# A change to a kernel

A Trainium2 kernel in raw Bass. Each change is traced through the code before it is run; then its result is given, and at the end why.

## The inputs

From the reference program:

~~~python
kernel_name = 'mk_seq_postln_d1_jaxref_r4_c0cd9e'
~~~

The reference program's inputs, by name, type and shape:

~~~text
L0_attn_x: float32 [8, 512, 256]
L0_attn_w_qkv: float32 [768, 256]
L0_attn_w_proj: float32 [256, 256]
L0_attn_q_norm_w: float32 [16]
L0_attn_k_norm_w: float32 [16]
L0_ffn_norm_weight: float32 [256]
L0_ffn_router_w: float32 [8, 256]
L0_ffn_sw1: float32 [256, 1024]
L0_ffn_sb1: float32 [1024]
L0_ffn_sw2: float32 [1024, 256]
L0_ffn_sb2: float32 [256]
L0_ffn_ew1: float32 [8, 256, 1024]
L0_ffn_eb1: float32 [8, 1024]
L0_ffn_ew2: float32 [8, 1024, 256]
L0_ffn_eb2: float32 [8, 256]
~~~

## The kernel

This version passes the check below. Parts that the changes do not touch are left out, as marked.

~~~python
from contextlib import ExitStack
import numpy as np
import concourse.bass as bass
from concourse import mybir
ALU = mybir.AluOpType
ACT = mybir.ActivationFunctionType
AX = mybir.AxisListType
F32 = mybir.dt.float32
F16 = mybir.dt.float16
BF16 = mybir.dt.bfloat16
I32 = mybir.dt.int32
U32 = mybir.dt.uint32
P = 128
NB, T, D = 8, 512, 256
NH, HD = 16, 16
NT = T // P
DC = D // P
NTOK = NB * T
# ... lines 19 to 21 left out
LN_EPS = 1e-5
FFN_EPS = 1e-8
ATT_SCALE = HD ** -0.5
WS = 16.0
# ... lines 26 to 31 left out
TT = 256
REGION = NTOK + TT
TOPK = 2
N_SHARED = NTOK // TT
N_EARLY = 6
N_LATE = N_SHARED - N_EARLY
N_ROUTED = (TOPK * NTOK) // TT + NE - 1
N_TILES = N_ROUTED + N_LATE
# ... lines 40 to 46 left out
SPARE = NE * REGION
N_ROWS = SPARE + (NE - 1) * TT
# ... lines 49 to 84 left out
UNITS = tuple(range(NPOS))
# ... lines 86 to 102 left out
CHUNKS = tuple(range(4 * LATE_E)) + tuple(range(4 * NE, N_CHUNKS))
# ... lines 104 to 107 left out
def early_order():
    pieces = [("H", 0, 0), ("H", 0, 1)]
    for m in range(1, N_EARLY):
        pieces += [("H", m, 0), ("H", m, 1), ("O", m - 1, 0), ("O", m - 1, 1)]
    return pieces + [("O", N_EARLY - 1, 0), ("O", N_EARLY - 1, 1)]
EARLY = tuple(zip(EARLY_AT, early_order()))
assert len(EARLY_AT) == 4 * N_EARLY and list(EARLY_AT) == sorted(EARLY_AT) and N_EARLY % 2 == 0
def early_due(g):
    return [piece for at, piece in EARLY if at == g]
DEEP = 6
SPREAD = ("E0", "L0 E1", "L1 E2", "L2 E3", "L3 E4", "L4 E5", "L5", "L6", "L7", "L8 L9")
assert len(SPREAD) == N_LATE
JOBS = [(int(j[1:]), None) if j[0] == "E" else (N_EARLY + int(j[1:]), N_ROUTED + int(j[1:]))
        for step in SPREAD for j in step.split()]
assert sorted(t for t, _ in JOBS) == list(range(N_SHARED))
def jobs_of(i):
    k = i - N_ROUTED
    lo = sum(len(step.split()) for step in SPREAD[:k])
# ... lines 126 to 131 stand in the diff
    return P if isinstance(h, int) and N_FULL <= 2 * h + par < N_ROUTED else TT
def landed(n):
    if not isinstance(n, int):
        return n * 32
    return 32 * min(n, N_FULL // 2) + 16 * max(n - N_FULL // 2, 0)
BANKS = {
    "ma": (("qk", QK), ("tq", TR), ("v", V)),
# ... lines 139 to 142 left out
def bank_order():
    nth = {}
    for bank, kinds in BANKS.items():
        jobs = sorted((NPOS * c + off, name, c, i) for name, offsets in kinds
                      for i, off in enumerate(offsets) if off is not None for c in range(NB))
# ... lines 148 to 152 left out
def program(nc, a, S, keep):
    with ExitStack() as ctx:
        def sb(name, shape, dt):
            return ctx.enter_context(nc.sbuf_tensor(name, shape, dt))
        def ps(name, cols):
            return ctx.enter_context(nc.psum_tensor(name, [P, cols], F32))
# ... lines 159 to 197 left out
        mhalf = keep["mhalf"]
# ... lines 199 to 232 left out
    with ExitStack() as ctx:
        def sb(name, shape, dt):
            return ctx.enter_context(nc.sbuf_tensor(name, shape, dt))
        def ps(name, cols):
            return ctx.enter_context(nc.psum_tensor(name, [P, cols], F32))
# ... lines 238 to 244 left out
        with ExitStack() as once:
            def scratch(name, shape, dt):
                return once.enter_context(nc.sbuf_tensor(name, shape, dt))
# ... lines 248 to 275 left out
        acc = [final(1).rearrange("p (j d) -> p j d", j=2) for _ in range(DEEP)]
        res = [final(1).rearrange("p (j d) -> p j d", j=2) for _ in range(DEEP)]
        ob = [final(1).rearrange("p (j d) -> p j d", j=2) for _ in range(DEEP)]
        st = sb("st", [P, DEEP, 2, 6], F32)
        mean_var = sb("mean_var", [P, DEEP, 2, 2], F32)
        var_eps = sb("var_eps", [P, DEEP, 2], F32)
        rstd = sb("rstd_f", [P, DEEP, 2], F32)
        shift = sb("shift_f", [P, DEEP, 2], F32)
        mean_neg = sb("mean_neg_f", [P, DEEP, 2], F32)
# ... lines 285 to 287 left out
        ybank = [ps(f"yb{i}", 512) for i in range(2)]
# ... lines 289 to 315 left out
        with nc.Block() as block:
            @block.sync
            def _(sp):
# ... lines 319 to 396 left out
                for e in range(NE):
                    row = sp.value_load(keep["ends"][0:1, e:e + 1], min_val=0, max_val=SPARE - TT)
                    sp.dma_start(a["xg_rows"][bass.ds(row, TT), :].rearrange("(j p) d -> p j d", p=P),
# ... lines 400 to 407 left out
                for par in range(2):
                    row = sp.value_load(tab[0:1, 1, par:par + 1], min_val=0, max_val=N_ROWS - TT)
                    sp.dma_start(xg[:, par, :, :], a["xg_rows"][bass.ds(row, TT), :].rearrange("(p j) d -> p j d", j=2)
# ... lines 411 to 418 left out
                def rest(s):
                    return a["resid"][s * TT:(s + 1) * TT, :].rearrange("(j p) d -> p j d", p=P)
                sp.wait_ge(S("y_ready"), N_EARLY)
                for u in range(2):
                    sp.wait_ge(S(f"y_stored{u}"), 16 * (N_EARLY // 2))
                for k in range(N_LATE):
                    if k >= 2:
                        sp.wait_ge(S(f"pre_stored{k % 2}"), 16 * (k // 2))
                    sp.dma_start(rs[:, k % 2], rest(N_EARLY + k)).then_inc(S(f"pre_in{k % 2}"), 16)
                    if k >= 1:
                        sp.wait_ge(S("pre_added"), k)
                        sp.dma_start(rest(N_EARLY + k - 1), rs[:, (k - 1) % 2]).then_inc(S(f"pre_stored{(k - 1) % 2}"), 16)
                sp.wait_ge(S("pre_added"), N_LATE)
                sp.dma_start(rest(N_SHARED - 1), rs[:, (N_LATE - 1) % 2]).then_inc(S(f"pre_stored{(N_LATE - 1) % 2}"), 16)
                def load_rest(n):
                    if n >= DEEP:
                        sp.wait_ge(S("routed_added"), n - DEEP + 1)
                    sp.dma_start(res[n % DEEP], rest(JOBS[n][0])).then_inc(S(f"res_in{n % DEEP}"), 16)
                def load_routed(n):
                    s = JOBS[n][0]
                    if n >= DEEP:
                        sp.wait_ge(S("routed_added"), n - DEEP + 1)
                    for k in range(TOPK):
                        row = 1 + k * NTOK + s * TT
                        sp.dma_start(yk[n % DEEP][:, k], a["y_tok"][row:row + TT, :].rearrange("(j p) d -> p j d", p=P)
                                     ).then_inc(S(f"y_in{n % DEEP}"), 16)
                def store(n):
                    s = JOBS[n][0]
                    sp.wait_ge(S("out_ready"), 2 * n + 2)
                    sp.dma_start(a["out"][s * TT:(s + 1) * TT, :].rearrange("(j p) d -> p j d", p=P), ob[n % DEEP]
                                 ).then_inc(S(f"out_stored{n % DEEP}"), 16)
                for u in range(2):
                    sp.wait_ge(S(f"pre_stored{u}"), 16 * (N_LATE // 2))
                sp.wait_ge(S("y_done"), N_EARLY + N_ROUTED)
                for n in range(DEEP):
                    load_rest(n)
                for par in range(2):
# ... lines 456 to 468 stand in the diff
                pool.memset(blank[:], 0.0).then_inc(S("tagged"), 1)
                pool.memset(mask_b[:], 0.0).then_inc(S("made"), 1)
                pool.memset(tri_h[:], 1.0).then_inc(S("made"), 1)
                pool.memset(mhalf[:], -0.5).then_inc(S("made"), 1)
                pool.iota(iota_i[:, 0, :], pattern=[[1, NE]], base=0, channel_multiplier=0).then_inc(S("made"), 1)
                pool.iota(iota_i[:, 1, :], pattern=[[REGION, NE]], base=0, channel_multiplier=0).then_inc(S("made"), 1)
                pool.memset(ones_h[:], 1.0).then_inc(S("made"), 1)
                pool.iota(io_i[:, 0:N_ROUTED], pattern=[[1, N_ROUTED]], base=0, channel_multiplier=0).then_inc(S("made"), 1)
                pool.iota(io_i[:, N_ROUTED:], pattern=[[TT, N_SHARED]], base=0, channel_multiplier=0).then_inc(S("made"), 1)
# ... lines 478 to 495 left out
                def swap(n):
# ... lines 497 to 504 left out
                    pool.tensor_tensor(r1[:, :, :, 0:hd2], q4[:, :, :, hd2:HD],
                                       stab[:, t, :, 0:hd2].unsqueeze(2).broadcast_to([P, 2, NH, hd2]),
                                       ALU.mult).then_inc(S("swap_done"), 1)
                    pool.tensor_tensor(r1[:, :, :, hd2:HD], q4[:, :, :, 0:hd2],
                                       stab[:, t, :, hd2:HD].unsqueeze(2).broadcast_to([P, 2, NH, hd2]),
                                       ALU.mult).then_inc(S("swap_done"), 1)
# ... lines 511 to 523 left out
                def norms(c, u):
# ... lines 525 to 527 left out
                    pool.tensor_tensor(v[1], v[0], mhalf[:], ALU.pow).then_inc(S("norm_steps"), 1)
                    pool.wait_ge(S("norm_steps"), 4 * k - 3)
                    pool.wait_ge(S("mean_neg"), k)
                    pool.tensor_tensor(vv[:, pair(u), 6], v[1], mv[:, pair(u), 0], ALU.mult).then_inc(S("shift_made"), 1)
                    pool.tensor_tensor(v[2], v[1], v[1], ALU.mult).then_inc(S("norm_steps"), 1)
                    pool.wait_ge(S("norm_steps"), 4 * k - 2)
                    pool.tensor_tensor(v[3], v[2], mv[:, pair(u), 1], ALU.mult).then_inc(S("norm_steps"), 1)
                    pool.wait_ge(S("norm_steps"), 4 * k - 1)
                    pool.tensor_scalar(v[4], v[3], FFN_EPS, None, ALU.add).then_inc(S("norm_steps"), 1)
                    pool.wait_ge(S("norm_steps"), 4 * k)
                    pool.tensor_tensor(v[5], v[4], mhalf[:], ALU.pow).then_inc(S("norms_ready"), 1)
                def scatter(c, t, k):
# ... lines 540 to 545 left out
                    pool.wait_ge(S("tagged"), TAGGED.index((c, t, k)) + 5)
# ... lines 547 to 555 left out
                def step(g):
# ... lines 557 to 568 left out
                    for kind, m, q in early_due(g - 1):
                        if kind == "H" and q == 1:
# ... lines 571 to 573 left out
                            pool.tensor_tensor(rs[:, m % 2], rs[:, m % 2], b2s[:].unsqueeze(1).broadcast_to([P, 2, D]),
                                               ALU.add).then_inc(S("e_biased"), 1)
                steps(step)
                def known(h, i):
                    par, slot = i % 2, i % 4
# ... lines 579 to 582 left out
                    pool.tensor_tensor(dest_f[:, par, 0:nj], xg[:, par, 0:nj, 2 * D], xg[:, par, 0:nj, 2 * D + 1], ALU.add
                                       ).then_inc(S("dest_known"), 1)
                    wait_apart(pool, S, "dest_known", h * 4 + 2 * par + 1)
                    pool.tensor_copy(dest[:, slot, 0:nj], dest_f[:, par, 0:nj]).then_inc(S("dest_known"), 1)
                def scatter_output(h, i):
                    par, slot = i % 2, i % 4
# ... lines 589 to 591 left out
                    wait_apart(pool, S, "y_ready", h * 2 + (N_EARLY + par + 1))
                    for j in range(rows_of(h, par) // P):
                        pool.indirect_dma_start(a["y_tok"], bass.IndirectOffsetOnAxis(ap=dest[:, slot, j:j + 1], axis=0),
                                                yb[:, par, j, :], None).then_inc(S(f"y_scattered{par}"), 16)
                def pre_add(k, count):
                    pool.wait_ge(S(f"pre_in{k % 2}"), count)
                    pool.tensor_tensor(rs[:, k % 2], rs[:, k % 2], b2s[:].unsqueeze(1).broadcast_to([P, 2, D]),
                                       ALU.add).then_inc(S("pre_added"), 1)
                def root(n):
                    slot = n % DEEP
                    pool.wait_ge(S("f_var"), 2 * n + 2)
                    pool.tensor_tensor(rstd[:, slot, :], var_eps[:, slot, :], mhalf[:], ALU.pow).then_inc(S("f_rstd"), 1)
                    pool.wait_ge(S("f_rstd"), n + 1)
                    pool.tensor_tensor(shift[:, slot, :], rstd[:, slot, :], mean_neg[:, slot, :], ALU.mult
                                       ).then_inc(S("f_shift"), 1)
# ... lines 607 to 615 left out
                        scatter_output(v * 4 + r // 2 - 2, r + 4)
                        if r % 4 == 3:
                            pre_add(r // 4 + 1, (v + r // 4) * 16)
                for i in range(LOOP_END, R_LAST + 1):
                    if i + 2 <= R_LAST:
                        known((i + 2) // 2, i + 2)
                    scatter_output(i // 2, i)
# ... lines 623 to 630 stand in the diff
                w = 3 * D
                act.wait_ge(S("wqkv_in"), 16)
                act.activation(wqkv[:, 0, :, :], stage[:, :, 0:w], ACT.Copy, scale=WS).then_inc(S("w_hi"), 1)
                act.wait_ge(S("xT_loaded"), 16)
                act.activation(xTh[:, 0, 0, :, :], xTf[:, :, :], ACT.Copy).then_inc(S("xT_hi"), 1)
                act.wait_ge(S("wproj_in"), 32)
                act.activation(wproj[:, 0, :, :], stage[:, :, w:w + D], ACT.Copy, scale=WS).then_inc(S("w_hi"), 1)
# ... lines 638 to 640 left out
                def exps(b, p):
# ... lines 642 to 647 left out
                    slot = slots[p % 2]
                    r = slice(2 * (u // 2), 2 * (u // 2) + 2)
                    if u in (0, 2):
                        dst, src = pp[:, r, 0:512], slot[:, :].rearrange("p (x q) -> p x q", x=2)
                    elif u in (1, 3):
                        dst, src = pp[:, r, 512:1024], slot[:, :].rearrange("p (x q) -> p x q", x=2)
                    else:
                        dst = pp[:, :, 1024:PW].rearrange("p (i x) q -> p i x q", x=2)
                        src = slot[:, :].rearrange("p (x i q) -> p i x q", x=2, i=2)
# ... lines 657 to 670 left out
                def roots(c, u):
                    k = 2 * c + u + 1
                    act.wait_ge(S("ss_done"), 2 * k)
                    flat = [x[:, pair(u), :].rearrange("p t h -> p (t h)") for x in (ssq, ms, lnv, ry)]
                    act.activation(flat[1], flat[0], ACT.Identity, bias=eps[:, 0:1], scale=1.0 / (HD * WS * WS)
                                   ).then_inc(S("ms_ready"), 1)
                    act.wait_ge(S("ms_ready"), k)
                    act.activation(flat[2], flat[1], ACT.Ln).then_inc(S("ln_done"), 1)
                    act.wait_ge(S("ln_done"), k)
                    act.activation(flat[3], flat[2], ACT.Exp, scale=-0.5).then_inc(S("ry_ready"), 1)
# ... lines 681 to 684 left out
                def early_rest(m):
                    act.wait_ge(S(f"x1_stored{m % 2}"), 16 * (m // 2 + 1))
                    act.dma_start(rs[:, m % 2], a["resid"][m * TT:(m + 1) * TT, :].rearrange("(j p) d -> p j d", p=P)
                                  ).then_inc(S(f"e_res_in{m % 2}"), 16)
                def early_hidden(m, q):
# ... lines 690 to 693 left out
                    if m >= 2:
                        act.wait_ge(S("y_done"), m - 1)
# ... lines 696 to 704 left out
                def early_step(g):
# ... lines 706 to 716 left out
                    for kind, m, q in early_due(g - 3):
                        if kind == "O" and q == 1:
                            act.wait_ge(S("y_ready"), m + 1)
# ... lines 720 to 723 left out
                def step(g):
# ... lines 725 to 737 left out
                    for c, u in due(V, g):
# ... lines 739 to 741 left out
                        act.activation(vst[:, c % 2, pair(u), :, 0:HD],
                                       ma[:, :].rearrange("p (t h d) -> p t h d", t=2, d=HD), ACT.Copy,
                                       scale=1.0 / WS).then_inc(S("ma_free"), 1)
# ... lines 745 to 764 left out
                    for k in chunk_due(g):
# ... lines 766 to 768 left out
                        act.activation(chunk_hl[:, k % 2, 0:H], chunk[k % 2], ACT.Copy, scale=WS
# ... lines 770 to 772 left out
                def load_rows(h, par):
                    row = act.value_load(tab[0:1, 1, bass.ds(h * 2 + par, 1)], min_val=0, max_val=N_ROWS - TT)
# ... lines 775 to 777 left out
                    act.dma_start(xg[:, par, 0:size // P, :],
                                  a["xg_rows"][bass.ds(row, size), :].rearrange("(p j) d -> p j d", j=size // P)
                                  ).then_inc(S(f"gathered{par}"), 16)
                def hidden(h, par, late=False):
                    i = h * 2 + par
                    e = SHARED if late else act.value_load(tab[0:1, 0, bass.ds(i, 1)], min_val=0, max_val=NE - 1)
                    m = N_EARLY + i
                    size = rows_of(h, par)
                    act.wait_ge(S("h_lo"), m * 2)
                    act.wait_ge(S("y_done"), m - 1)
                    for c in range(HC):
# ... lines 789 to 791 left out
                        act.activation(hf[:, c, 0:size], hb[c // 2][:, (c % 2) * TT:(c % 2) * TT + size], ACT.Relu,
                                       bias=bias, scale=1.0 / WS).then_inc(S("relu_done"), 1)
# ... lines 794 to 797 left out
                    if not isinstance(h, int) and late or isinstance(h, int) and N_ROUTED <= i + 2 < N_TILES:
                        row = (i + 2 + N_EARLY - N_ROUTED) * P
                        act.dma_start(xgT[:, par].rearrange("p k t -> p (k t)"), a["xnT_rows"][bass.ds(row, P), :]
# ... lines 801 to 804 left out
                def step(h, par, i):
                    if i is None or i + 3 <= R_LAST:
                        load_rows(h + 1 + par, 1 - par)
                    hidden(h + par, 1 - par, i == R_LAST)
                def split(h, par):
                    k = h * 2 + (par + 4 * LATE_E - 2)
                    wait_apart(act, S, f"chunk_in{par}", h * 16 + 16 * (len(CHUNKS) // 2))
                    wait_apart(act, S, "chunk_lo", h * 2 + (par + len(CHUNKS) - 2))
                    act.activation(split_w(k, 0), raw_w(k), ACT.Copy, scale=WS).then_inc(S("chunk_hi"), 1)
                routed_split(act, step, split)
                def finish(n):
                    slot = n % DEEP
                    act.wait_ge(S("f_shift"), n + 1)
# ... lines 818 to 823 stand in the diff
                    if i + 1 < N_TILES:
                        hidden((i + 1) // 2, (i + 1) % 2, True)
                    if i > N_ROUTED:
                        for n in jobs_of(i - 1):
                            finish(n)
                for n in jobs_of(N_TILES - 1):
                    finish(n)
            @block.vector
            def _(dve):
# ... lines 833 to 842 left out
                def low(k, dst, lo, hi, scale):
                    dve.wait_ge(S("w_hi"), k + 1)
                    dve.scalar_tensor_tensor(dst[:, 1, :, :], stage[:, :, lo:hi], scale, dst[:, 0, :, :],
                                             ALU.mult, ALU.subtract).then_inc(S("w_lo"), 1)
                low(0, wqkv, 0, w, WS)
# ... lines 848 to 850 left out
                for qk in range(2):
                    for half in range(2):
                        here = slice(half * hd2, half * hd2 + hd2)
                        other = slice(hd2 - half * hd2, HD - half * hd2)
                        wb = nw[:, qk, here].unsqueeze(1).broadcast_to([P, NT, hd2])
                        wo = nw[:, qk, other].unsqueeze(1).broadcast_to([P, NT, hd2])
                        dve.scalar_tensor_tensor(ctab[:, :, qk, here], trig[:, :, 0, :], 1.0 / WS, wb,
                                                 ALU.mult, ALU.mult).then_inc(S("rope_made"), 1)
                        dve.scalar_tensor_tensor(stab[:, :, qk, here], trig[:, :, 1, :], (2 * half - 1) / WS, wo,
                                                 ALU.mult, ALU.mult).then_inc(S("rope_made"), 1)
                dve.wait_ge(S("rope_made"), 8)
                low(1, wproj, w, w + D, WS)
# ... lines 863 to 867 left out
                def rope(c, t):
                    n = 4 * c + t
                    dve.wait_ge(S("qk_copied"), n + 1)
                    dve.tensor_tensor(rot[:].rearrange("p (k h d) -> p k h d", k=2, d=HD),
                                      qk_raw[:, n % 2, :].rearrange("p (k h d) -> p k h d", k=2, d=HD),
                                      ctab[:, t].unsqueeze(2).broadcast_to([P, 2, NH, HD]), ALU.mult
# ... lines 874 to 877 left out
                    dve.tensor_reduce(ssq[:, t, :], sq[:].rearrange("p (h d) -> p h d", d=HD), AX.X, ALU.add
# ... lines 879 to 884 left out
                def refined(c, u):
                    k = 2 * c + u + 1
                    dve.wait_ge(S("ry_ready"), k)
                    flat = [x[:, pair(u), :].rearrange("p t h -> p (t h)") for x in (ms, ry, rn)]
# ... lines 889 to 898 left out
                def nat_low(c, t):
                    n = 4 * c + t
                    dve.wait_ge(S("nat_hi"), n + 1)
                    half = nat[:, n % 2].rearrange("p k h d -> p (k h) d")
                    then(dve.tensor_tensor(half[:, :, HD:2 * HD], qn[:, n % 2, :].rearrange("p (h d) -> p h d", d=HD),
                                           half[:, :, 0:HD], ALU.subtract), "nat_lo", n + 1)
                def averaged(c, t):
# ... lines 906 to 909 left out
                    dve.tensor_tensor(an[:, t % 2, :].rearrange("p (h d) -> p h d", d=HD), o3[:, :, 0:HD],
                                      rcp[:, t, :].unsqueeze(2).broadcast_to([P, NH, HD]),
                                      ALU.mult).then_inc(S(free), 1)
# ... lines 913 to 918 left out
                def added(c, u):
# ... lines 920 to 923 left out
                    dve.scalar_tensor_tensor(y0[:, pair(u), :].rearrange("p t d -> p (t d)"), mb[:, :], 1.0 / WS,
                                             xin[:, pair(u), :].rearrange("p t d -> p (t d)"),
                                             ALU.mult, ALU.add).then_inc(S("mb_free"), 1)
# ... lines 927 to 1014 left out
                    dve.tensor_tensor(keep["ends"][:], n, base, ALU.add).then_inc(S("ends_ready"), 1)
# ... lines 1016 to 1072 left out
                def early_out(m):
                    dve.wait_ge(S("y_done"), m + 1)
# ... lines 1075 to 1077 left out
                    dve.scalar_tensor_tensor(yb[:, m % 2], ybank[m % 2][:, :].rearrange("p (j d) -> p j d", j=2), 1.0 / WS,
                                             rs[:, m % 2], ALU.mult, ALU.add).then_inc(S("y_ready"), 1)
                def step(g):
# ... lines 1081 to 1126 left out
                    for k in chunk_due(g - 1):
                        dve.wait_ge(S("chunk_hi"), k + 1)
                        dve.scalar_tensor_tensor(chunk_hl[:, k % 2, H:2 * H], chunk[k % 2], WS, chunk_hl[:, k % 2, 0:H],
                                                 ALU.mult, ALU.subtract).then_inc(S("chunk_lo"), 1)
                steps(step)
                def then_apart(ins, name, count):
                    ins.then_inc(S(name), 1)
                    wait_apart(dve, S, name, count)
                def split_hidden(h, par):
                    m = N_EARLY + h * 2 + par
                    for half in range(2):
                        cs = slice(half * HC // 2, (half + 1) * HC // 2)
                        size = rows_of(h, par)
                        dve.wait_ge(S("h_hi"), m * 2 + half + 1)
                        dve.tensor_tensor(hh[:, par, 1, cs, 0:size], hf[:, cs, 0:size], hh[:, par, 0, cs, 0:size],
                                          ALU.subtract).then_inc(S("h_lo"), 1)
                def output(h, par):
                    i = h * 2 + par
                    dve.wait_ge(S("y_done"), N_EARLY + i + 1)
                    if isinstance(h, int) and h == 0:
                        dve.wait_ge(S(f"y_stored{par}"), N_EARLY // 2 * 16)
# ... lines 1148 to 1151 left out
                    dve.scalar_tensor_tensor(yb[:, par, 0:nj], ybank[par][:, 0:nj * D].rearrange("p (j d) -> p j d", j=nj), 1.0 / WS,
                                             b2bc[:, bass.ds(e * D, D)].unsqueeze(1).broadcast_to([P, nj, D]),
                                             ALU.mult, ALU.add).then_inc(S("y_ready"), 1)
                def started(n):
                    i, slot = JOBS[n][1], n % DEEP
                    dve.wait_ge(S(f"res_in{slot}"), 16 * (n // DEEP + 1))
                    if n >= DEEP:
                        dve.wait_ge(S("out_ready"), 2 * (n - DEEP + 1))
                    dve.wait_ge(S("y_done"), N_EARLY + i + 1)
                    dve.scalar_tensor_tensor(acc[slot], ybank[i % 2][:, :].rearrange("p (j d) -> p j d", j=2), 1.0 / WS,
                                             res[slot], ALU.mult, ALU.add).then_inc(S("y_ready"), 1)
                def add_routed(n, base):
                    s, slot = JOBS[n][0], n % DEEP
                    dve.wait_ge(S(f"y_in{slot}"), (n // DEEP + 1) * (TOPK * 16))
                    dve.wait_ge(S(f"res_in{slot}"), 16 * (n // DEEP + 1))
                    if base is acc:
                        dve.wait_ge(S("y_ready"), N_EARLY + JOBS[n][1] + 1)
                    elif n >= DEEP:
                        dve.wait_ge(S("out_ready"), 2 * (n - DEEP + 1))
                    for k in range(TOPK):
                        for j in range(2):
                            col = s * 2 * TOPK + j * TOPK + k
# ... lines 1174 to 1187 stand in the diff
                        dve.bn_stats(st[:, slot, j, :], acc[slot][:, j, :]).then_inc(S("f_st"), 1)
                    for j in range(2):
                        wait_apart(dve, S, "f_st", n * 2 + 1 + j)
                        dve.bn_aggr(mean_var[:, slot, j, :], st[:, slot, j, :]).then_inc(S("f_mv"), 1)
                    dve.wait_ge(S("f_mv"), n * 2 + 2)
                    dve.tensor_scalar(mean_neg[:, slot, :], mean_var[:, slot, :, 0], -1.0, None, ALU.mult
                                      ).then_inc(S("f_var"), 1)
                    dve.tensor_scalar(var_eps[:, slot, :], mean_var[:, slot, :, 1], LN_EPS, None, ALU.add).then_inc(S("f_var"), 1)
                def step(h, par, i):
                    if i is None or i + 2 <= R_LAST:
# ... lines 1198 to 1202 left out
                def split(h, par):
                    k = h * 2 + (par + 4 * LATE_E - 2)
                    wait_apart(dve, S, "chunk_hi", h * 2 + (par + len(CHUNKS) - 1))
                    dve.scalar_tensor_tensor(split_w(k, 1), raw_w(k), WS, split_w(k, 0), ALU.mult, ALU.subtract
                                             ).then_inc(S("experts_in"), 4)
                    wait_apart(dve, S, "experts_in", h * 8 + (4 * par + 16 * LATE_E - 4))
                    dve.sem_inc(S("chunk_lo"), 1)
                routed_split(dve, step, split)
                for i in range(N_ROUTED, N_TILES):
                    if i + 1 < N_TILES:
# ... lines 1213 to 1222 stand in the diff
            def _(pe):
                pe.wait_ge(S("w_lo"), 1)
                pe.wait_ge(S("const_ready"), 2)
                pieces = [(x, y, c) for c in range(DC) for x, y in ((0, 0), (0, 1), (1, 0))]
                def scores(b, p):
                    g, u = p // 5, p % 5
                    par = b % 2
# ... lines 1230 to 1232 left out
                    slot = slots[p % 2]
# ... lines 1234 to 1239 left out
                    for n, (pr, j, col) in enumerate(jobs):
                        for x in range(2):
                            rows = slice(64 * x, 64 * x + 64)
                            pe.matmul(slot[:, 512 * x + col:512 * x + col + T - P * j],
                                      stk[rows, par, 1, pr, P * j:P * j + P],
                                      stk[rows, par, 0, pr, P * j:T], start=(n == 0), stop=False, skip_group_check=True)
                    for x in range(2):
                        out = slot[:, 512 * x:512 * x + 512][:, diag[1]]
# ... lines 1248 to 1251 left out
                        last = pe.matmul(out, ident_b[:], mask_b[:, 0:diag[0], :], start=False, stop=True, skip_group_check=True)
                    last.then_inc(S("unit_ready"), 1)
                def attended(c, g):
# ... lines 1255 to 1260 left out
                    for j in range(NT):
                        for r in range(4):
                            last = pe.matmul(pv_bank[32 * r:32 * r + 32, P * j:T],
# ... lines 1264 to 1266 left out
                    last.then_inc(S("pv_done"), 1)
                def product(out, c, t, cols):
                    for n, (x, y, k) in enumerate(pieces):
                        last = pe.matmul(out, xTh[:, c % 2, x, k, P * t:P * t + P], wqkv[:, y, k, cols],
                                         start=(n == 0), stop=(n == len(pieces) - 1))
                    return last
                def stacked(c, t):
# ... lines 1274 to 1276 left out
                    for i in range(8):
                        last = pe.transpose(ma[:, 64 * i:64 * i + 64].bitcast(F16),
                                            nat[:, n % 2, 0, 2 * i:2 * i + 2, :].rearrange("p h d -> p (h d)"), ident_h[:])
                    last.then_inc(S("tq_done"), 1)
                    if NTH["tk", c, t]:
                        pe.wait_ge(S("mc_free"), NTH["tk", c, t])
                    for i in range(8):
                        last = pe.transpose(mc[:, 64 * i:64 * i + 64].bitcast(F16),
                                            nat[:, n % 2, 1, 2 * i:2 * i + 2, :].rearrange("p h d -> p (h d)"), ident_h[:])
                    last.then_inc(S("tk_done"), 1)
                def rows_turned(bank, rows, u):
                    for j in range(2):
                        for k in range(4):
                            i = 64 * (4 * j + k)
                            last = pe.transpose(bank[:, i:i + 64].bitcast(F16),
                                                rows[:, 2 * u + j, P * k:P * k + P], ident_h[:])
                    return last
                def counted():
                    pe.wait_ge(S("msum_done"), NB + 1)
                    pe.wait_ge(S("mc_free"), NTH["rank", NB - 1, 0] + 1)
                    for s in range(NT):
                        last = pe.matmul(mc[:, 64:64 + NE], ones_h[:], msum[:, s, :], start=(s == 0), stop=(s == NT - 1))
                    last.then_inc(S("counted"), 1)
                PIECES = ((0, 0), (0, 1), (1, 0))
                def early_hidden(m, q):
# ... lines 1302 to 1306 left out
                    for hc in range(q * HC // 2, (q + 1) * HC // 2):
# ... lines 1308 to 1310 left out
                        for c in range(DC):
                            for x, w in PIECES:
                                col = c * 2 * CH + w * CH + hc * P
                                last = pe.matmul(hb[hc // 2][:, (hc % 2) * TT:(hc % 2) * TT + TT],
# ... lines 1315 to 1317 left out
                        if hc % 2:
                            last.then_inc(S("h_done"), 1)
                def turn_rows(h, par):
# ... lines 1321 to 1328 left out
                    for k in range(4):
                        for j in range(rows_of(h, par) // P):
                            c = (2 * k + j) * 64
                            last = pe.transpose(tr[par][:, c:c + 64].bitcast(F16), xg[:, par, j, P * k:P * k + P], ident[:])
                    last.then_inc(S("tr_done"), 1)
                def early_output(m, j):
# ... lines 1335 to 1343 left out
                    for hc in range(HC):
                        for x, w in PIECES:
                            col = (DC + hc * D // CH) * 2 * CH + w * CH + hc * D % CH
                            last = pe.matmul(ybank[m % 2][:, j * D:(j + 1) * D], hh[:, m % 2, x, hc, P * j:P * j + P],
# ... lines 1348 to 1351 left out
                def step(g):
# ... lines 1353 to 1366 left out
                    for c, u in due(V, g):
                        pe.wait_ge(S("ma_free"), NTH["v", c, u])
                        for j in range(2):
                            last = product(ma[:, j * D:(j + 1) * D], c, 2 * u + j, slice(2 * D, 3 * D))
                        last.then_inc(S("v_done"), 1)
                    for c, t in due(NAT, g):
# ... lines 1373 to 1375 left out
                        for q in range(4):
                            last = pe.transpose(mb[:, P * q:P * q + P], raw[:, c % 2, q, P * t:P * t + P], ident_f[:])
                        last.then_inc(S("nat_done"), 1)
# ... lines 1379 to 1382 left out
                    for c, u in due(PROJ, g):
# ... lines 1384 to 1386 left out
                        for j in range(2):
                            for n, (x, y, k) in enumerate(pieces):
                                last = pe.matmul(mb[:, j * D:(j + 1) * D], aT[:, u, j, x * DC + k, :], wproj[:, y, k, :],
                                                 start=(n == 0), stop=(n == len(pieces) - 1))
                        last.then_inc(S("proj_done"), 1)
# ... lines 1392 to 1395 left out
                    for c, _ in due(LG, g):
                        pe.wait_ge(S("mc_free"), max(NTH["lg", c, 0], NTH["xn", c, 1] + 1))
                        four = [(x, y, k) for k in range(DC) for x in range(2) for y in range(2)]
                        for t in range(NT):
                            for n, (x, y, k) in enumerate(four):
                                last = pe.matmul(mc[:, t * NE:(t + 1) * NE], xnT[:, t // 2, x * DC + k, t % 2, :], wrout[:, y, k, :],
                                                 start=(n == 0), stop=(n == len(four) - 1))
                        last.then_inc(S("lg_done"), 1)
                    for c, _ in due(RANK, g):
# ... lines 1405 to 1412 left out
                        for i in range(NT):
                            last = pe.matmul(mc[:, 0:NT * NE].rearrange("p (t e) -> p t e", e=NE), ones_h[:],
                                             msum[:, i, :].unsqueeze(1).broadcast_to([P, NT, NE]),
                                             start=False, stop=(i == NT - 1), skip_group_check=True)
                        last.then_inc(S("rank_done"), 1)
                    if g == TABLE:
                        counted()
                    for kind, m, q in early_due(g):
                        if kind == "H":
                            early_hidden(m, q)
                        else:
                            if m == N_EARLY - 1 and q == 1:
# ... lines 1425 to 1428 left out
                def weights(e, chunk, w, col, n):
                    if e is None:
                        return wts_s[:, chunk * 2 * CH + w * CH + col:chunk * 2 * CH + w * CH + col + n]
                    return wts[:, bass.ds(e * EW + (chunk * 2 * CH + w * CH + col), n)]
                def hidden(h, par, late=False):
                    i = h * 2 + par
                    size = rows_of(h, par)
                    if late:
                        e = None
                        pe.wait_ge(S(f"x_in{par}"), (h - first(par) + N_EARLY // 2 + 1) * 16)
# ... lines 1439 to 1442 left out
                    for hc in range(HC):
                        if hc % 2 == 0:
                            pe.wait_ge(S("relu_done"), (N_EARLY + i - 1) * HC + hc + 2)
                        n = 0
                        for c in range(DC):
                            for x, w in PIECES:
                                last = pe.matmul(hb[hc // 2][:, (hc % 2) * TT:(hc % 2) * TT + size],
                                                 weights(e, c, w, hc * P, P), xgT[:, par, x * DC + c, 0:size],
                                                 start=(n == 0), stop=(n == 5))
                                n += 1
                        if hc % 2:
                            last.then_inc(S("h_done"), 1)
                def output(h, par, late=False):
                    i = h * 2 + par
# ... lines 1457 to 1471 stand in the diff
                    if i is None or i + 2 <= R_LAST:
                        turn_rows(h + 1, par)
                    hidden(h + par, 1 - par, i == R_LAST)
                    output(h, par)
                routed_tiles(pe, step)
                hidden(first(0), 0, True)
                output(first(1), 1, True)
                with pe.Fori(first(0), N_TILES // 2) as h:
# ... lines 1480 to 1483 left out
                output(N_TILES // 2, 0, True)
assert (LOOP_END - 4) % 8 == 0 and N_ROUTED % 2 == 1 and N_LATE % 2 == 0
def layer(nc, a):
    with ExitStack() as ctx:
        named = {}
        def S(name):
            if name not in named:
                named[name] = ctx.enter_context(nc.semaphore(name))
            return named[name]
        keep = {
            "slots": ctx.enter_context(nc.sbuf_tensor("keep_slots", [P, 2 * NTILE], F32)),
            "weights": ctx.enter_context(nc.sbuf_tensor("keep_weights", [P, 2 * NTILE], F32)),
            "msum": ctx.enter_context(nc.sbuf_tensor("keep_msum", [P, NT, NE], F16)),
            "tab": ctx.enter_context(nc.sbuf_tensor("keep_tab", [1, 2, N_ROUTED], I32)),
            "ends": ctx.enter_context(nc.sbuf_tensor("keep_ends", [1, NE], I32)),
            "mhalf": ctx.enter_context(nc.sbuf_tensor("keep_mhalf", [P, 2], F32)),
            "ident": ctx.enter_context(nc.sbuf_tensor("keep_ident", [P, P], F16)),
# ... lines 1501 to 1536 left out
~~~

## The check

Each version is built for the chip and then run in the instruction-level simulator with its race detector on. The run must end, and the outputs must be finite and agree with the reference within bounds. A version can fail by a data race, a semaphore race, a deadlock, NaN or inf, wrong values, a read of memory that it has not written, or a refusal by the build. The simulator fills memory that was never written with NaN and refuses most reads of bytes that still belong to an earlier tile. The race detector takes semaphore waits and drains, with what follows from them, as order. Queue order serves between TensorE's matmuls and transposes, except in the row-tile case below; on another engine it does not order a compute instruction's write after an earlier compute instruction's read, whatever the distance. It also counts as data races, when nothing orders them, two engines on one PSUM bank and 32-partition quadrant, reads included; two matmuls from different row tiles of one tiling mode into one bank and quadrant; and two Pool instructions in which different Q7 cores both read or both write the same 16 partitions, the cores being counted from each operand's start partition. A wait on an engine's compute instruction covers its earlier compute instructions. Most reads of SBUF or PSUM bytes last written under another tensor's name are refused, padding included.

## Change 1, to the kernel above

~~~diff
--- before.py
+++ after.py
@@ -126,6 +126,7 @@
     return range(lo, lo + len(SPREAD[k].split()))
 def job_of(i):
     return [t for _, t in JOBS].index(i)
+ADDED = tuple(range(N_SHARED - 2)) + (N_SHARED - 1, N_SHARED - 2)
 def first(par):
     return (N_ROUTED + 1 - par) // 2
 def rows_of(h, par):
@@ -456,13 +457,19 @@
                     sp.wait_ge(S(f"y_scattered{par}"), landed((N_ROUTED + 1 - par) // 2))
                 for n in range(DEEP):
                     load_routed(n)
-                for n in range(N_SHARED):
+                for n in range(N_SHARED - 1):
                     store(n)
                     if n + DEEP < N_SHARED:
                         load_rest(n + DEEP)
                         load_routed(n + DEEP)
+                n = N_SHARED - 1
+                for j in range(2):
+                    row = JOBS[n][0] * TT + j * P
+                    sp.wait_ge(S("out_ready"), 2 * n + 1 + j)
+                    sp.dma_start(a["out"][row:row + P, :], ob[n % DEEP][:, j, :]).then_inc(S(f"out_stored{n % DEEP}"), 16)
                 for n in range(DEEP):
-                    sp.wait_ge(S(f"out_stored{n}"), 16 * len(range(n, N_SHARED, DEEP)))
+                    halves = n == (N_SHARED - 1) % DEEP
+                    sp.wait_ge(S(f"out_stored{n}"), 16 * (len(range(n, N_SHARED, DEEP)) + halves))
             @block.gpsimd
             def _(pool):
                 pool.memset(ident_f[:], 0.0).then_inc(S("made"), 1)
@@ -623,8 +630,17 @@
                     k = (i - LOOP_END) // 3 + (LOOP_END - 4) // 4 + 1
                     if (i - LOOP_END) % 3 == 0 and k < N_LATE:
                         pre_add(k, 16 * (k // 2 + 1))
-                for n in range(N_SHARED):
+                for n in range(N_SHARED - 1):
                     root(n)
+                n = N_SHARED - 1
+                slot = n % DEEP
+                for j in range(2):
+                    pool.wait_ge(S("f_var"), 2 * n + 2 + 2 * j)
+                    pool.tensor_tensor(rstd[:, slot, j:j + 1], var_eps[:, slot, j:j + 1], mhalf[:, 0:1], ALU.pow
+                                       ).then_inc(S("f_rstd"), 1)
+                    pool.wait_ge(S("f_rstd"), n + 1 + j)
+                    pool.tensor_tensor(shift[:, slot, j:j + 1], rstd[:, slot, j:j + 1], mean_neg[:, slot, j:j + 1], ALU.mult
+                                       ).then_inc(S("f_shift"), 1)
             @block.scalar
             def _(act):
                 nc.scalar.preload_act_table_set("natural_log_exp_and_others")
@@ -818,6 +834,8 @@
                     if n >= DEEP:
                         act.wait_ge(S(f"out_stored{slot}"), 16 * (n // DEEP))
                     for j in range(2):
+                        if n == N_SHARED - 1:
+                            act.wait_ge(S("f_shift"), n + 1 + j)
                         act.activation(ob[slot][:, j, :], acc[slot][:, j, :], ACT.Identity, bias=shift[:, slot, j:j + 1],
                                        scale=rstd[:, slot, j:j + 1]).then_inc(S("out_ready"), 1)
                 for i in range(N_ROUTED, N_TILES):
@@ -1174,14 +1192,21 @@
                             dve.scalar_tensor_tensor(acc[slot][:, j, :], yk[slot][:, k, j, :], keep["weights"][:, col:col + 1],
                                                      (base if k == 0 else acc)[slot][:, j, :],
                                                      ALU.mult, ALU.add).then_inc(S("weighted"), 1)
-                        dve.wait_ge(S("weighted"), n * 4 + 2 + 2 * k)
+                        dve.wait_ge(S("weighted"), ADDED.index(n) * 4 + 2 + 2 * k)
                     dve.sem_inc(S("routed_added"), 1)
-                def finish_add(n):
+                def closed(n):
                     i, slot = JOBS[n][1], n % DEEP
-                    dve.wait_ge(S("y_done"), N_EARLY + i + 1)
-                    flat = acc[slot].rearrange("p j d -> p (j d)")
-                    then_apart(dve.scalar_tensor_tensor(flat, ybank[i % 2][:, :], 1.0 / WS, flat, ALU.mult, ALU.add),
-                               "y_ready", N_EARLY + i + 1)
+                    for j in range(2):
+                        dve.wait_ge(S("y_done"), N_EARLY + i + 1 + j)
+                        half = acc[slot][:, j, :]
+                        then_apart(dve.scalar_tensor_tensor(half, ybank[(i + j) % 2][:, j * D:(j + 1) * D], 1.0 / WS, half,
+                                                            ALU.mult, ALU.add), "y_ready", N_EARLY + i + 1 + j)
+                        then_apart(dve.bn_stats(st[:, slot, j, :], half), "f_st", n * 2 + 1 + j)
+                        then_apart(dve.bn_aggr(mean_var[:, slot, j, :], st[:, slot, j, :]), "f_mv", n * 2 + 1 + j)
+                        dve.tensor_scalar(mean_neg[:, slot, j:j + 1], mean_var[:, slot, j, 0:1], -1.0, None, ALU.mult
+                                          ).then_inc(S("f_var"), 1)
+                        dve.tensor_scalar(var_eps[:, slot, j:j + 1], mean_var[:, slot, j, 1:2], LN_EPS, None, ALU.add
+                                          ).then_inc(S("f_var"), 1)
                 def measured(n):
                     slot = n % DEEP
                     for j in range(2):
@@ -1213,10 +1238,13 @@
                         split_hidden((i + 1) // 2, (i + 1) % 2)
                     last = job_of(N_TILES - 1)
                     for n in jobs_of(i):
-                        add_routed(n, acc if JOBS[n][1] is not None and n != last else res)
                         if n == last:
-                            finish_add(n)
+                            closed(n)
+                            continue
+                        add_routed(n, acc if JOBS[n][1] is not None else res)
                         measured(n)
+                    if i == N_TILES - 2:
+                        add_routed(last, res)
                     if i < N_TILES - 1:
                         started(job_of(i))
             @block.tensor
@@ -1457,15 +1485,20 @@
                     e = None if late else pe.value_load(tab[0:1, 0, bass.ds(i, 1)], min_val=0, max_val=NE - 1)
                     pe.wait_ge(S("h_lo"), (N_EARLY + i + 1) * 2)
                     pe.wait_ge(S("y_ready"), N_EARLY + i - 1)
+                    ends = isinstance(h, int) and i == N_TILES - 1
                     for j in range(rows_of(h, par) // P):
                         n = 0
+                        if ends and j == 1:
+                            pe.wait_ge(S("y_ready"), N_EARLY + i)
                         for hc in range(HC):
                             for x, w in PIECES:
-                                last = pe.matmul(ybank[par][:, j * D:(j + 1) * D],
+                                last = pe.matmul(ybank[1 - par if ends and j else par][:, j * D:(j + 1) * D],
                                                  hh[:, par, x, hc, P * j:P * j + P],
                                                  weights(e, DC + hc * D // CH, w, hc * D % CH, D),
                                                  start=(n == 0), stop=(n == 3 * HC - 1))
                                 n += 1
+                        if ends and j == 0:
+                            last.then_inc(S("y_done"), 1)
                     last.then_inc(S("y_done"), 1)
                 hidden(0, 0)
                 def step(h, par, i):
~~~

### Trace

1. The hunks.
- Hunk 1: new tuple `ADDED`, jobs 0..13, 15, 14.
- Hunk 2 (SP): `store` runs for n < 15; job 15 is stored as two halves on `out_ready` and `out_stored3`; the final wait gains `halves`.
- Hunk 3 (Pool): `root` for n < 15; job 15 per half on `f_var`, `f_rstd`, `f_shift`, touching `rstd`, `shift`, `var_eps`, `mean_neg`, `mhalf[:, 0:1]`.
- Hunk 4 (ACT): extra `f_shift` wait in `finish(15)`.
- Hunk 5 (DVE): `weighted` count uses `ADDED.index(n)`; `finish_add` becomes `closed`, touching, among others, `acc`, both `ybank`, `st`, `mean_var`, `mean_neg`, `var_eps`, `y_done`, `y_ready`, `f_st`, `f_mv`, `f_var`.
- Hunk 6 (DVE): `add_routed(last, res)` moves to the end of the jobs of i = N_TILES − 2.
- Hunk 7 (PE): the last tile's j = 1 half goes to `ybank[1 - par]`, with a new `y_ready` wait and an extra `y_done` increment.

2. Numbers. NTOK = 4096, N_SHARED = 16, N_LATE = 10, DEEP = 6. NE is left out, so R = N_ROUTED, odd by the assert. N_TILES = R + 10; the last tile is i = R + 9, even, par 0, matching `output(N_TILES // 2, 0, True)` with h·2 = R + 9. That h is an int, so `ends` is true there only.
JOBS order: 0 E0, 1 L0, 2 E1, 3 L1, 4 E2, 5 L2, 6 E3, 7 L3, 8 E4, 9 L4, 10 E5, 11 L5, 12 L6, 13 L7, 14 L8, 15 L9.
`jobs_of` by step k: {0}, {1,2}, {3,4}, {5,6}, {7,8}, {9,10}, {11}, {12}, {13}, {14,15}. `last` = 15, slot 3; job 14 has slot 2.

3. New DVE order. Step k = 8: `add_routed(13, acc)`, `measured(13)`, `add_routed(15, res)`, `started(14)`. Step k = 9: `add_routed(14, acc)`, `measured(14)`, `closed(15)`. The add order 13, 15, 14 equals `ADDED`. Waits on `weighted`: job 13 at 54, 56; job 15 (index 14) at 58, 60; job 14 (index 15) at 62, 64. Each count is the running total of four increments a job, so they are exact.

4. Can the earlier `add_routed(15, res)` deadlock? It needs `y_in3` ≥ 96, `res_in3` ≥ 48 and `out_ready` ≥ 20. SP issues `load_rest(15)` and `load_routed(15)` after `store(9)` (`out_ready` ≥ 20) and `routed_added` ≥ 10. Slot 3 holds jobs 3, 9, 15, giving 3 × 32 and 3 × 16. `out_ready` 20 comes from `finish(9)`, which ACT issues at step k = 6 after `hidden(R+7)`. It needs `f_shift` 10, from `measured(9)` at DVE step 5. ACT's `hidden(R+7)` waits on `h_lo` from `split_hidden(R+6)`, DVE step 5, and on `y_done` of tile R+5. None of these lies behind DVE step 8, so no cycle forms.

5. Does the swapped order mislead `routed_added`? The largest wait is n − DEEP + 1 = 10 for n = 15; increments 1..10 still belong to jobs 0..9. The swap changes only increments 15 and 16.

6. Write of `acc[3]` by job 15 after its earlier readers. ACT's `finish(9)` is covered by `out_ready` ≥ 2·(15 − 5) = 20 in the `elif n >= DEEP` branch. `measured(9)`'s `bn_stats` reads precede `f_var`, `f_shift` and `finish(9)`, so the same wait covers them. `closed(15)` reads `acc[3]` after `weighted` ≥ 60, already waited.

7. PSUM banks. Tile m raises `y_done` and `y_ready` to N_EARLY + m + 1. Write B = 6 + R + 9.
- j = 0 writes `ybank[0][:, 0:256]` after `y_ready` ≥ B − 1, which is `started(13)`, the read of tile R+7 from `ybank[0]`. It raises `y_done` to B + 1.
- j = 1 writes `ybank[1][:, 256:512]`. The last reader of `ybank[1]` is `started(14)` (tile R+8, odd), whose increment makes `y_ready` = 6 + R + 9 = B. The new line `pe.wait_ge(S("y_ready"), N_EARLY + i)` is exactly B. `y_done` then reaches B + 2.
- `closed` j = 0 waits B + 1 and reads `ybank[i % 2]` = bank 0 columns 0:256, while PE writes only bank 1. j = 1 waits B + 2 and reads `ybank[(i + 1) % 2]` = bank 1 columns 256:512, as written.
The Trainium skill, "PSUM — Partial Sum Buffer", states that two engines collide on one bank even at different columns; here the two halves sit in different banks, and each is guarded. The group in bank 1 opens with `start=(n == 0)` since `n = 0` is reset per j, so the old tile is overwritten.

8. Can PE's new wait block? `started(14)` needs `res_in2` ≥ 48, `y_done` ≥ B (tile R+8, issued earlier on PE), `out_ready` ≥ 18, and the completion of the waits of step 4 in front of it. `split_hidden(R+9)` heads DVE step 8, so `h_lo` is delivered first. Nothing here needs the last tile's output.

9. Do other waits see the extra increments? ACT's `hidden` waits `y_done` ≥ m − 1, at most B − 1. `started(14)` waits B, and B + 1 implies it. On `y_ready`, `add_routed(14, acc)` waits 6 + R + 8 + 1 = B; DVE waits at B, B + 1, B + 2 in turn, each before its next increment. PE's wait at B has B + 1 behind PE's own j = 0 group only, so B + 1 may land around that wait; both come from DVE compute in order, and a wait on an engine's compute instruction covers its earlier compute instructions. The thresholds stay unambiguous.

10. Statistics in `closed(15)`. After `measured(14)`, `f_st`, `f_mv` and `f_var` stand at 30. j = 0: `f_st` 31, `f_mv` 31, `f_var` 31, 32. j = 1: `f_st` 32, `f_mv` 32, `f_var` 33, 34. Each read follows a `then_apart` wait: `bn_stats` after `y_ready`, `bn_aggr` after `f_st`, both `tensor_scalar` after `f_mv`. j = 1 writes disjoint slices. Slot 3's earlier readers (job 9: DVE, `root(9)`, `finish(9)`) are covered by `out_ready` ≥ 20 from step 6. The body of `wait_apart` is left out.

11. Pool. j = 0 waits `f_var` ≥ 32, j = 1 waits 34, covering both `mean_neg` and `var_eps`. After `root(14)`, `f_rstd` and `f_shift` are 15; waits `n + 1 + j` = 16, 17 match. Shapes are [128, 1] in SBUF, all from partition 0, so each core keeps its own 16 partitions. `mhalf` is the `keep` tensor written by the earlier memset. `rstd[:, 3]` and `shift[:, 3]` were last read by `finish(9)`, ordered through `out_ready` 20 → DVE → `f_var`.

12. ACT. `finish(15)` waits `f_shift` ≥ 16, `out_stored3` ≥ 32 (stores of jobs 3, 9), then 16 and 17 per half; `out_ready` becomes 31, 32.

13. SP. Waits 31 and 32 match. JOBS[15][0] = 15, rows 3840..3967 and 3968..4095; `(j p) d` puts j-major rows there, the same mapping. The two half stores share `out_stored3`, and the Trainium skill, "DMA: Bandwidth & Descriptors", warns that an intermediate count is ambiguous with two DMAs in flight. ACT's wait at 32 precedes both halves through `out_ready`. No wait sits at 48; the final one is 16 × (3 + 1) = 64, the full count. Other slots: `range(n, 16, 6)` gives 3, 3, 3 and 2, 2 stores, all issued by `range(15)`. All loads n + 6 ≤ 15 remain.

14. Weighing. Counts on all eight semaphores agree, no cycle appears, and values equal the old sums. The riskiest new access is PE's write into `ybank[1]` against the read by `started(14)`, closed by `pe.wait_ge(S("y_ready"), N_EARLY + i)`; next is the shared `out_stored3`, closed by the wait at 64. The forecast is a pass.

Verdict before the run: it passes the check (chance of passing: 90 in 100).

### Result

The version passed the check. It also gave the right result on a Trainium2 chip.

## Why change 1 passed

A near version failed with a data race:

~~~text
PsumBankConflict: PSUM bank conflict (core 0): DVE READ(yb0) and the earlier PE WRITE(yb0) both use PSUM bank 4, partitions 0-31, and nothing orders them: the earlier instruction is PE instruction #8536 and engine DVE is only synchronized with PE instructions through #8512.
Prior Instruction I-19438 :  PE Matmult out=[dt.float32@yb0_set+256:[[512, 128], [1, 256]]] in=[dt.float16@wts_s_set+6912:[[8192, 128], [1, 256]], dt.float16@hh_set+3968:[[8192, 128], [1, 128]]] start_tensor_calc=False stop_tensor_calc=True tile_size=(128, 128) tile_position=(0, 0)  update:S[y_done]++1
[cut]
~~~

From that version to this one:

~~~diff
--- before.py
+++ after.py
@@ -1200,5 +1200,5 @@
                         dve.wait_ge(S("y_done"), N_EARLY + i + 1 + j)
                         half = acc[slot][:, j, :]
-                        then_apart(dve.scalar_tensor_tensor(half, ybank[i % 2][:, j * D:(j + 1) * D], 1.0 / WS, half,
+                        then_apart(dve.scalar_tensor_tensor(half, ybank[(i + j) % 2][:, j * D:(j + 1) * D], 1.0 / WS, half,
                                                             ALU.mult, ALU.add), "y_ready", N_EARLY + i + 1 + j)
                         then_apart(dve.bn_stats(st[:, slot, j, :], half), "f_st", n * 2 + 1 + j)
@@ -1486,14 +1486,17 @@
                     pe.wait_ge(S("h_lo"), (N_EARLY + i + 1) * 2)
                     pe.wait_ge(S("y_ready"), N_EARLY + i - 1)
+                    ends = isinstance(h, int) and i == N_TILES - 1
                     for j in range(rows_of(h, par) // P):
                         n = 0
+                        if ends and j == 1:
+                            pe.wait_ge(S("y_ready"), N_EARLY + i)
                         for hc in range(HC):
                             for x, w in PIECES:
-                                last = pe.matmul(ybank[par][:, j * D:(j + 1) * D],
+                                last = pe.matmul(ybank[1 - par if ends and j else par][:, j * D:(j + 1) * D],
                                                  hh[:, par, x, hc, P * j:P * j + P],
                                                  weights(e, DC + hc * D // CH, w, hc * D % CH, D),
                                                  start=(n == 0), stop=(n == 3 * HC - 1))
                                 n += 1
-                        if isinstance(h, int) and i == N_TILES - 1 and j == 0:
+                        if ends and j == 0:
                             last.then_inc(S("y_done"), 1)
                     last.then_inc(S("y_done"), 1)
~~~

The easiest place to break was the last tile's output. `closed` reads half j = 0 from PSUM once the first `y_done` increment arrives, while TensorE still accumulates half j = 1. The rule comes from the check and from the Trainium skill, "PSUM — Partial Sum Buffer": two engines on one bank and quadrant collide even at disjoint columns. The message agrees with it.

The near version kept both halves in `ybank[par]` and read `ybank[i % 2]`. Its message names I-19438, a matmul into `yb0_set+256` with 256 columns, `stop_tensor_calc=True` and `S[y_done]++1`: the closing matmul of half j = 1. DVE was synchronized only through #8512, 24 PE instructions before #8536, likely the end of half j = 0; the read is likely the j = 0 `scalar_tensor_tensor` in `closed`. In the original kernel the same shared bank was safe, because `finish_add` waited for the one `y_done` increment that followed both halves.

This version writes j = 1 to `ybank[1 - par if ends and j else par]` and reads `ybank[(i + j) % 2]`, so the halves use different banks. The borrowed bank was last read by `started(14)`, and `pe.wait_ge(S("y_ready"), N_EARLY + i)` orders the write after that read; a version without this wait was not run.

The trace in hindsight. Step 7 decided it: half j = 0 is read from `ybank[0]` while TensorE writes only `ybank[1]`, and the `y_ready` count matches the increment of `started(14)`. Step 14 says "all eight semaphores"; the change alters waits or increments on at least ten: `weighted`, `y_done`, `y_ready`, `f_st`, `f_mv`, `f_var`, `f_rstd`, `f_shift`, `out_ready`, `out_stored3`. Step 14 ranks the `started(14)` read as riskiest, whereas the near run points to the bank split itself. Steps 9 and 10 rested on the left-out body of `wait_apart`; step 2 did not need the left-out NE, since it kept `N_ROUTED` as R and used only the assert that R is odd. The pass settles, for the checker, step 9's doubt over `y_ready` and step 13's over the shared `out_stored3`.

To carry over. When a change signals part of a matmul output early so that another engine can start reading, check that the part still being written lies in a different PSUM bank or quadrant. If it borrows another bank, check that the write waits for that bank's last reader.
